# A change to a kernel

A Trainium2 kernel in raw Bass. Each change is traced through the code before it is run; then its result is given, and at the end why.

## The inputs

From the reference program:

~~~python
kernel_name = 'mk_gnn_ffn_d1_gnn_r8_b8a4d5'
~~~

The reference program's inputs, by name, type and shape:

~~~text
x: float32 [1250, 768]
src: int32 [41250]
dst: int32 [41250]
L0_gnn_W1: float32 [768, 768]
L0_gnn_att_src1: float32 [768]
L0_gnn_att_dst1: float32 [768]
L0_gnn_b1: float32 [768]
L0_gnn_W2: float32 [768, 768]
L0_gnn_att_src2: float32 [768]
L0_gnn_att_dst2: float32 [768]
L0_gnn_b2: float32 [768]
L0_ffn_Wqkv: float32 [768, 2304]
L0_ffn_Wproj: float32 [768, 768]
L0_ffn_Wrouter: float32 [768, 8]
L0_ffn_W1: float32 [8, 768, 384]
L0_ffn_W2: float32 [8, 384, 768]
L0_ffn_ln1_g: float32 [768]
L0_ffn_ln1_b: float32 [768]
L0_ffn_ln2_g: float32 [768]
L0_ffn_ln2_b: float32 [768]
~~~

## The kernel

This version passes the check below. Parts that the changes do not touch are left out, as marked.

~~~python
import numpy as np
import concourse.bass as bass
from concourse import mybir
from contextlib import ExitStack
N = 1250
P = 125
T = N // P
D = 768
KD = D // 128
HALF = D // 2
# ... lines 11 to 17 stand in the diff
EPS = 1e-5
SLOPE = 0.2
FAR = 1e30
# ... lines 21 to 26 stand in the diff
ECOLS = LEAD + 3 * 128
ALL_STEPS = 1 + LEAD + EROWS + (-(1 + LEAD + EROWS)) % 4
# ... lines 29 to 31 left out
class Order:
    def __init__(self, eng, sem):
        self.eng, self.sem, self.base, self.turn, self.n = eng, sem, 0, 0, 0
    def did(self, ins):
        ins.then_inc(self.sem, 1)
        self.n += 1
    def wait(self):
        self.eng.wait_ge(self.sem, self.turn + (self.base + self.n))
    def loop(self, i, per):
        self.base, self.n, self.turn, self.per = self.base + self.n, 0, i * per, per
# ... lines 42 to 44 left out
def build(nc, x, src, dst, gw1, gas1, gad1, gb1, gw2, gas2, gad2, gb2,
          wqkv, wproj, wrouter, w1, w2, ln1g, ln1b, ln2g, ln2b, out):
# ... lines 47 to 50 left out
    ds = bass.ds
    hid_d = nc.dram_tensor("hid_d", (N, D), f32).ap()
# ... lines 53 to 59 stand in the diff
        n = int(np.prod(shape[1:])) * size[dt]
        n = (n + 31) // 32 * 32
        if at is None:
            at = top[0]
            top[0] += n
        put.end = at + n
        assert base + put.end <= nc.sbuf_usable_end, (name, put.end)
        return nc.alloc_sbuf_tensor_at(name, shape, dt, offset=base + at)
# ... lines 68 to 73 left out
    ed = put("ed", [P, T], f32)
    ed02 = put("ed02", [P, T], f32)
# ... lines 76 to 82 stand in the diff
    brow = put("brow", [P, D], f32)
    WAT = top[0]
# ... lines 85 to 116 left out
    GRAPH_TOP = top[0]
    XT = FREE
# ... lines 119 to 126 stand in the diff
    k2 = put("k2", [128, 2, N], f32r, at=put.end)
    raw = put("raw", [128, 2, N], f32, at=put.end)
# ... lines 129 to 136 stand in the diff
    vtin = put("vtin", [P, 2, D], f32, at=put.end)
    vxhi = put("vxhi", [128, 2, D - 18], f32r, at=put.end)
    vxlo = put("vxlo", [128, 2, D - 18], f32r, at=put.end)
    wphi = put("wphi", [128, KD, D], f32r, at=XT)
# ... lines 141 to 157 stand in the diff
    w2lo = put("w2lo", [128, KF, D], f32r, at=put.end)
    w1st = put("w1st", [128, KD, FF], f32, at=put.end)
    w2st = put("w2st", [128, KF, D], f32, at=put.end)
    assert put.end <= VAT
    hthi = put("hthi", [128, KF, N], f32r, at=XN2)
    htlo = put("htlo", [128, KF, N], f32r, at=put.end)
# ... lines 164 to 176 left out
    with ctx:
        ps = ctx.enter_context(nc.psum_tensor("ps", [128, 8 * BANK], f32))
        sems = {}
        def sem(name):
            if name not in sems:
                sems[name] = ctx.enter_context(nc.semaphore(name))
            return sems[name]
        def bank(b, rows=128, cols=BANK):
            return ps[0:rows, b * BANK:b * BANK + cols]
        def two(b, rows, cols):
            return ps[0:rows, b * BANK:(b + 2) * BANK].rearrange("p (a c) -> p a c", a=2)[:, :, 0:cols]
# ... lines 188 to 190 left out
        def alone(eng):
            eng.sem_inc(sem("passed"), 1)
# ... lines 193 to 202 left out
        def load_split_sp(sp, n, dram, stage):
            for k in range(KD):
                if k >= 2:
                    sp.wait_ge(sem("w_lo"), KD * n + k - 1)
                sp.dma_start(stage[:, k % 2, :], dram[k * 128:(k + 1) * 128, :]).then_inc(sem(f"w_in{k % 2}"), 16)
        def split_act(act, n, stage, hi):
            for k in range(KD):
                act.wait_ge(sem(f"w_in{k % 2}"), 16 * (KD // 2 * n + k // 2 + 1))
                act.activation(hi[:, k, :], stage[:, k % 2, :], ACT.Copy).then_inc(sem("w_hi"), 1)
        def split_pool(pool, n, stage, hi, lo):
            for k in range(KD):
                pool.wait_ge(sem("w_hi"), KD * n + k + 1)
                pool.tensor_tensor(lo[:, k, :], stage[:, k % 2, :], hi[:, k, :].bitcast(f32), ALU.subtract)\
# ... lines 216 to 221 stand in the diff
                for k in range(KD):
                    last = pe.transpose(ps[:, (2 * u + k // 3) * BANK + k % 3 * P:(2 * u + k // 3) * BANK + (k % 3 + 1) * P],
                                        tile[:, k * 128:(k + 1) * 128], ident[0:P, 0:P])
                last.then_inc(sem("tile_raw"), 1)
            def product(t, u):
                pe.wait_ge(sem("tile_lo"), t + (T * n + 3))
                pe.wait_ge(sem("tile_yfree"), t + (T * n + 1))
                for h in range(2):
                    for k in range(KD):
                        last = three(pe, bank(4 + 2 * u + h, P, HALF), hi[:, u, k * P:(k + 1) * P],
                                     lo[:, u, k * P:(k + 1) * P], whi_[:, k, h * HALF:(h + 1) * HALF],
                                     wlo_[:, k, h * HALF:(h + 1) * HALF], k == 0, k == KD - 1)
                last.then_inc(sem("tile_y"), 1)
            transposes(0, 0)
            with pe.Fori(0, T // 2 - 1) as i:
                transposes(2 * i + 1, 1)
                product(2 * i, 0)
                transposes(2 * i + 2, 0)
                product(2 * i + 1, 1)
            transposes(T - 1, 1)
            product(T - 2, 0)
            product(T - 1, 1)
        def gemm_hi(act, n, hi, t, u):
            act.wait_ge(sem("tile_raw"), t + (T * n + 3))
            act.wait_ge(sem("tile_y"), t + (T * n + 1))
            act.activation(halves(hi[:, u, :]), two(2 * u, 128, 3 * P), ACT.Copy).then_inc(sem("tile_hi"), 1)
        def gemm_lo(dve, n, hi, lo, t, u):
            dve.wait_ge(sem("tile_hi"), t + (T * n + 1))
            dve.tensor_tensor(halves(lo[:, u, :]), two(2 * u, 128, 3 * P), halves(hi[:, u, :]).bitcast(f32),
                              ALU.subtract).then_inc(sem("tile_lo"), 1)
        def ring_sp(sp, n, dram, ring):
            with sp.Fori(0, T // 2) as i:
                for u in range(2):
                    sp.wait_ge(sem("tile_raw"), 2 * i + (T * n + u + 1))
                    sp.dma_start(ring[:, u, :], dram.rearrange("(t p) d -> p t d", p=P)[:, ds(2 * i + u, 1), :])\
                        .then_inc(sem(f"tile_in{u}"), 16)
        def scores_dve(dve, n, i, u):
            t = 2 * i + u
            y = two(4 + 2 * u, P, HALF)
            dve.wait_ge(sem("tile_y"), t + (T * n + 3))
# ... lines 262 to 269 left out
        def scores_act(act, n, i, u):
            t = 2 * i + u
            act.wait_ge(sem("tile_y"), t + (T * n + 3))
# ... lines 273 to 353 left out
        def agg_act(act, n, extra=None):
# ... lines 355 to 362 left out
            def step(t, u, more, done=None):
                act.wait_ge(sem("agg_l"), t + (T * n + 1))
                act.activation(lg2[:, u, :], lg2[:, u, :], ACT.Exp, bias=zsum[:, u, 0:1]).then_inc(sem("agg_e"), 1)
                act.wait_ge(sem("agg_raw"), t + (T * n + 3))
                act.wait_ge(sem("agg_sum"), t + (T * n + 1))
                act.activation(halves(pthi[:, u, 0:1000]), two(0, P, 500), ACT.Copy).then_inc(sem("agg_hi"), 1)
                act.activation(pthi[:, u, 1000:N], bank(2, P, 250), ACT.Copy).then_inc(sem("agg_hi"), 1)
# ... lines 370 to 381 left out
        def agg_dve(dve, order, n, finish, finish_steps):
            def maximum(t, u):
                dve.wait_ge(sem("agg_cand"), t + (T * n + 1))
                order.did(dve.tensor_reduce(zsum[:, u, 2:3], cand[:, :], AX.X, ALU.max))
                order.wait()
                dve.sem_inc(sem("agg_maxed"), 1)
                order.did(dve.tensor_scalar(zsum[:, u, 3:4], zsum[:, u, 2:3], ed[:, ds(t, 1)], -1.0, ALU.add, ALU.mult))
                order.wait()
                dve.scalar_tensor_tensor(zsum[:, u, 0:1], zsum[:, u, 3:4], SLOPE, zsum[:, u, 3:4], ALU.mult, ALU.min)\
                    .then_inc(sem("agg_m"), 1)
# ... lines 392 to 401 left out
            def lower(t, u):
                dve.wait_ge(sem("agg_hi"), 2 * t + (2 * T * n + 2))
                dve.tensor_tensor(halves(ptlo[:, u, 0:1000]), two(0, P, 500), halves(pthi[:, u, 0:1000]).bitcast(f32), ALU.subtract)
                dve.tensor_tensor(ptlo[:, u, 1000:N], bank(2, P, 250), pthi[:, u, 1000:N].bitcast(f32), ALU.subtract)\
                    .then_inc(sem("agg_lo"), 1)
            def ending(t, u):
# ... lines 408 to 410 left out
                order.wait()
                finish(t, u)
            def step(t, u, more, done):
# ... lines 414 to 420 left out
            maximum(0, 0)
            step(0, 0, True, None)
            with dve.Fori(0, T // 2 - 1) as i:
                order.loop(i, 2 * (2 + 1 + finish_steps))
                step(2 * i + 1, 1, True, 2 * i)
                step(2 * i + 2, 0, True, 2 * i + 1)
# ... lines 427 to 436 stand in the diff
                for m in range(2):
                    for c, (at, n) in enumerate(CHUNKS):
                        if m:
                            pe.wait_ge(sem("raw_set"), 6 * p + c + 1)
                        for k in range(KD):
# ... lines 442 to 459 stand in the diff
                for t in range(T):
# ... lines 461 to 516 stand in the diff
                rough(0, 0, t)
            maxima(0, 0)
            with pe.Fori(0, H // 2 - 1) as p:
                pair(p, False)
            pair(H // 2 - 1, True)
        def attention_act(act):
            def split_qk(p):
                act.wait_ge(sem("wq_in"), 32 * p + 32)
                if not isinstance(p, int):
                    act.wait_ge(sem("qk_raw"), 6 * p)
                act.activation(wqhi[:, :, :, :].rearrange("p m k c -> p (m k c)"),
                               wqst[:, :, :, :].rearrange("p m k c -> p (m k c)"), ACT.Copy).then_inc(sem("wq_hi"), 1)
            def set_raw(p):
                if not isinstance(p, int):
                    act.wait_ge(sem("qk_split"), 2 * p)
                for m in range(2):
                    for c, (at, n) in enumerate(CHUNKS):
                        act.wait_ge(sem("qk_raw"), 6 * p + 3 * m + c + 1)
                        act.activation(raw[:, m, at:at + n], bank(c, 128, n), ACT.Copy).then_inc(sem("raw_set"), 1)
            def set_k(p, e):
# ... lines 537 to 631 stand in the diff
        def experts_pe(pe):
            def expert(e):
# ... lines 634 to 662 left out
        def _(sp):
# ... lines 664 to 702 left out
            def g2_rows(t, u, more):
                if more:
                    sp.wait_ge(sem("xres_free"), t + 1)
                    sp.dma_start(xres[:, u, :], x_t[:, ds(t + 2, 1), :]).then_inc(sem(f"xres_in{u}"), 16)
# ... lines 707 to 719 left out
            enter(sp, "sync", PH_G2)
            load_split_sp(sp, 2, wqkv[:, 2 * D:3 * D], wvst)
# ... lines 722 to 759 stand in the diff
            enter(sp, "sync", PH_O)
            leave(sp, "sync")
            def load_w1(e):
                sp.wait_ge(sem("w1_lo"), e + 1)
                sp.dma_start(w1st[:, :, :], w1.rearrange("e (k r) f -> e r k f", r=128)[ds(e, 1), :, :, :]
# ... lines 765 to 778 left out
            for t in range(T):
                sp.wait_ge(sem("final"), t + 1)
                sp.dma_start(out.rearrange("(t p) d -> p t d", p=P)[:, t, :], acc[:, t, :]).then_inc(sem("out"), 16)
            sp.wait_ge(sem("out"), 16 * T)
        @block.gpsimd
        def _(pool):
            order = Order(pool, sem("pool_order"))
# ... lines 786 to 798 left out
            order.wait()
            order.did(pool.affine_select(out=ident[:, :], in_=ident[:, :], compare_op=ALU.not_equal, fill=1.0,
                                         base=0, pattern=[[-1, 128]], channel_multiplier=1))
            order.wait()
            pool.sem_inc(sem("consts"), 1)
            for t in range(T):
                pool.wait_ge(sem("ln_sum"), t + 1)
                pool.tensor_scalar(lnc[:, t, 1:2], lnc[:, t, 0:1], -1.0 / D, None, ALU.mult).then_inc(sem("ln_mean"), 1)
            pool.wait_ge(sem("ln_sq"), T)
            pool.tensor_scalar(lnc[:, :, 3:4], lnc[:, :, 2:3], 1.0 / D, EPS, ALU.mult, ALU.add).then_inc(sem("ln_var"), 1)
# ... lines 809 to 817 left out
            def affine(t, u):
                pool.wait_ge(sem("xn_normed"), t + 1)
                pool.tensor_tensor(xnb[:, u, :], xnb[:, u, :], lnrow[:, 0, :], ALU.mult).then_inc(sem("xn_scaled"), 1)
                pool.wait_ge(sem("xn_scaled"), t + 1)
                pool.tensor_tensor(xnb[:, u, :], xnb[:, u, :], lnrow[:, 1, :], ALU.add).then_inc(sem("xn_row"), 1)
            pool.wait_ge(sem("lnrow_in"), 32)
# ... lines 824 to 830 stand in the diff
                for part, tile, big in (("hi", vxhi, xthi), ("lo", vxlo, xtlo)):
                    if part == "hi":
                        pool.wait_ge(sem("tile_hi"), t + (2 * T + 1))
                    else:
                        pool.wait_ge(sem("tile_lo"), t + (2 * T + 3))
                    alone(pool)
                    last = pool.tensor_copy(big[:, :, ds(t * P, P)], tile[:, u, :].rearrange("p (k c) -> p k c", k=KD))
# ... lines 838 to 840 left out
                whole(2 * i + 1, 1)
            leave(pool, "gpsimd")
# ... lines 843 to 848 stand in the diff
            order.wait()
            pool.sem_inc(sem("heads_clear"), 1)
            pool.sem_inc(sem("wq_lo"), 1)
            def split_qk(p):
# ... lines 853 to 865 stand in the diff
                at_ = acc[:, ds(t, 1), :].rearrange("p o d -> p (o d)")
                pool.wait_ge(sem("n2_normed"), t + 1)
                alone(pool)
                pool.tensor_tensor(xt_, xt_, row2[:, 0, :], ALU.mult).then_inc(sem("n2_scaled"), 1)
                pool.wait_ge(sem(f"x1r_in{u}"), 16 * i + 16)
                alone(pool)
                pool.tensor_tensor(at_, at_, x1in[:, u, :], ALU.add).then_inc(sem("x1r_free"), 1)
# ... lines 873 to 897 left out
        def _(pe):
# ... lines 899 to 905 left out
            pe.matmul(ps[0:1, 2 * BANK:2 * BANK + 1], viol[:, 0:1], viol[:, 1:2], start=True, stop=True).then_inc(sem("viol_sum"), 1)
# ... lines 907 to 909 left out
            pe.sem_inc(sem("tile_raw"), 2)
            pe.sem_inc(sem("tile_y"), 2)
            pe.sem_inc(sem("agg_raw"), 2)
            pe.sem_inc(sem("agg_sum"), 2)
            def count_edges(steps):
                turns = steps // 4
                with pe.Fori(0, T // 2) as jj:
                    for v in range(2):
                        pe.wait_ge(sem("block_read"), 2 * jj + v + 1)
                        def turn(r, first, last):
                            for u in range(4):
                                pe.wait_ge(sem("oh_ready"), (2 * jj + v) * steps + r * 4 + (u + 1))
# ... lines 922 to 930 left out
                        pe.wait_ge(sem("oh_free"), (2 * jj + v + 1) * steps + 4)
# ... lines 932 to 948 left out
            def slot_ready(m):
                def ready(t, u):
                    pe.wait_ge(sem(f"tile_in{u}"), 8 * t + (8 * T * m + 16 - 8 * u))
                return ready
# ... lines 953 to 959 left out
            gemm_pe(pe, 2, lambda t, u: vtin[:, u, :], slot_ready(1), vxhi, vxlo, wvhi, wvlo)
            leave(pe, "tensor")
            enter(pe, "tensor", PH_V)
            attention_pe(pe)
# ... lines 964 to 970 stand in the diff
            for t in range(T):
                pe.wait_ge(sem("t2_lo"), t + 1)
                for k in range(KD):
                    at = (t % 2 * 2 + k // 3) * BANK + k % 3 * P
                    last = pe.transpose(ps[:, at:at + P], xn2[:, t, k * 128:(k + 1) * 128], ident[0:P, 0:P])
# ... lines 976 to 992 left out
        def _(act):
            for t in range(T):
# ... lines 995 to 997 left out
                act.activation(esb[:, 0:D], xall[:, t, :], ACT.Copy, accum_out=lnc[:, t, 0:1]).then_inc(sem("ln_sum"), 1)
# ... lines 999 to 1010 left out
            with act.Fori(0, T // 2) as jj:
                for v in range(2):
# ... lines 1013 to 1015 left out
                    act.activation(far[:, ds(2 * jj + v, 1), :].rearrange("p o n -> p (o n)"), got, ACT.Relu,
                                   scale=-FAR, bias=viol[0:P, 2:3]).then_inc(sem("block_read"), 1)
# ... lines 1018 to 1020 left out
            def normed(t, u):
                act.wait_ge(sem("tile_raw"), t + 1)
                act.activation(tin[:, u, :], xall[:, ds(t, 1), :].rearrange("p o d -> p (o d)"), ACT.Copy,
                               scale=lnc[:, ds(t, 1), 5:6].rearrange("p o c -> p (o c)")).then_inc(sem("h1_row"), 1)
# ... lines 1025 to 1050 left out
            split_act(act, 2, wvst, wvhi)
            def v_hi(t, u):
                act.wait_ge(sem("v_copied"), t + 1)
# ... lines 1054 to 1061 stand in the diff
                v_hi(2 * i + 1, 1)
                v_out(2 * i, 0)
                v_hi(2 * i + 2, 0)
                v_out(2 * i + 1, 1)
            v_hi(T - 1, 1)
            v_out(T - 2, 0)
            v_out(T - 1, 1)
            leave(act, "scalar")
            enter(act, "scalar", PH_V)
# ... lines 1071 to 1077 stand in the diff
                act.wait_ge(sem("rstd_c"), t + 1)
# ... lines 1079 to 1091 stand in the diff
            enter(act, "scalar", PH_O)
            with act.Fori(0, T // 2) as i:
                for u in range(2):
                    t = 2 * i + u
                    act.wait_ge(sem("t2_raw"), t + 3)
                    act.activation(yhi[:, :, ds(t * P, P)].rearrange("p (a k) c -> p a k c", a=2),
# ... lines 1098 to 1107 left out
            act.activation(wrhi[:, :, :], wrst[:, :, :], ACT.Copy).then_inc(sem("wr_hi"), 1)
            for c, (at, n) in enumerate(CHUNKS):
                act.wait_ge(sem("logt_raw"), c + 1)
                act.activation(logt[:, at:at + n], bank(c, NE, n), ACT.Copy).then_inc(sem("logt"), 1)
            act.wait_ge(sem("gap"), 1)
            act.activation(gcol[:, :, 1:2], gcol[:, :, 0:1], ACT.Exp).then_inc(sem("gap_exp"), 1)
# ... lines 1114 to 1116 left out
            def expert(e, more):
                act.wait_ge(sem("hid"), 9 * e + 1)
                split_w("w2", e, w2st, w2hi)
                for j in range(KF * len(CHUNKS)):
# ... lines 1121 to 1124 left out
                    act.activation(gel[:, j % 3, 0:n], bank(j % 3, 128, n), ACT.Gelu).then_inc(sem("gelu"), 1)
# ... lines 1126 to 1131 left out
        def _(dve):
            order = Order(dve, sem("dve_order"))
            dve.sem_inc(sem("tile_lo"), 2)
# ... lines 1135 to 1145 left out
            order.wait()
# ... lines 1147 to 1149 left out
            order.wait()
            order.did(dve.tensor_tensor(lohi[:, 0, :], lohi[:, 0, :], lohi[:, 1, :], ALU.add))
            order.wait()
# ... lines 1153 to 1189 left out
            def finish1(t, u):
# ... lines 1191 to 1193 left out
                order.wait()
# ... lines 1195 to 1206 left out
            def moments(row, u, c, v):
                for h in range(2):
                    order.did(dve.bn_stats(bn[:, u, 6 * h:6 * h + 6], row[:, h * HALF:(h + 1) * HALF]))
                order.wait()
                alone(dve)
                order.did(dve.bn_aggr(stat[:, u, c:c + 2], bn[:, u, :]))
                order.wait()
                dve.tensor_scalar(stat[:, u, c + 1:c + 2], stat[:, u, c + 1:c + 2], EPS, None, ALU.add).then_inc(sem(f"var_{v}"), 1)
            def inverse(t, u, c, v):
                dve.wait_ge(sem(f"root_{v}"), t + 1)
                order.did(dve.reciprocal(stat[:, u, c + 2:c + 3], stat[:, u, c + 1:c + 2]))
                order.wait()
                dve.scalar_tensor_tensor(stat[:, u, c + 3:c + 4], stat[:, u, c:c + 1], -1.0, stat[:, u, c + 2:c + 3],
                                         ALU.mult, ALU.mult).then_inc(sem(f"rstd_{v}"), 1)
            def finish2(t, u):
# ... lines 1222 to 1224 left out
                order.wait()
# ... lines 1226 to 1228 left out
                order.wait()
# ... lines 1230 to 1247 left out
            dve.sem_inc(sem("xar_free"), 2)
            def residual(t, u):
                row = acc[:, ds(t, 1), :].rearrange("p o d -> p (o d)")
                dve.wait_ge(sem("tile_y"), t + (3 * T + 3))
                dve.wait_ge(sem(f"xar_in{u}"), 8 * t + (16 - 8 * u))
                order.did(dve.tensor_tensor(halves(row), two(4 + 2 * u, P, HALF), halves(xain[:, u, :]), ALU.add))
                order.wait()
                dve.sem_inc(sem("xar_free"), 1)
# ... lines 1256 to 1270 stand in the diff
            enter(dve, "vector", PH_O)
            dve.sem_inc(sem("t2_lo"), 2)
            with dve.Fori(0, T // 2) as i:
                for u in range(2):
                    t = 2 * i + u
                    dve.wait_ge(sem("t2_hi"), t + 1)
                    dve.tensor_tensor(ylo[:, :, ds(t * P, P)].rearrange("p (a k) c -> p a k c", a=2),
                                      two(2 * u, 128, 3 * P).rearrange("p a (k c) -> p a k c", c=P),
                                      yhi[:, :, ds(t * P, P)].rearrange("p (a k) c -> p a k c", a=2).bitcast(f32),
                                      ALU.subtract).then_inc(sem("t2_lo"), 1)
# ... lines 1281 to 1283 left out
            dve.tensor_tensor(wrlo[:, :, :], wrst[:, :, :], wrhi[:, :, :].bitcast(f32), ALU.subtract).then_inc(sem("wr_split"), 1)
            dve.wait_ge(sem("logit_raw"), 1)
            order.did(dve.tensor_copy(logit[:, :, :].rearrange("p t e -> p (t e)"), ps[0:P, 3 * BANK:3 * BANK + T * NE]))
            order.wait()
            for t in range(T):
                order.did(dve.max(top8[:, t, :], logit[:, t, :]))
            order.wait()
            for t in range(T):
                order.did(dve.max_index(ix8[:, t, :], top8[:, t, :], logit[:, t, :]))
            order.wait()
            order.did(dve.tensor_copy(ixf[:, :, :], ix8[:, :, 0:2]))
            order.did(dve.tensor_tensor(gcol[:, :, 0:1], top8[:, :, 1:2], top8[:, :, 0:1], ALU.subtract))
            order.wait()
# ... lines 1297 to 1299 left out
            order.wait()
            order.did(dve.reciprocal(gcol[:, :, 2:3], gcol[:, :, 0:1]))
            order.wait()
# ... lines 1303 to 1307 left out
            order.wait()
# ... lines 1309 to 1311 left out
            order.wait()
            order.did(dve.tensor_tensor(gate[:, :, :], hot[:, 0, :, :], hot[:, 1, :, :], ALU.add))
            order.wait()
# ... lines 1315 to 1318 left out
            def expert(e, last):
# ... lines 1320 to 1329 left out
                for t in range(T):
                    dve.wait_ge(sem("ey"), T * e + (t + 1))
                    dve.scalar_tensor_tensor(halves(acc[:, t, :]), two(3 + 2 * (t % 2), P, HALF), gate[:, t, ds(e, 1)],
                                             halves(acc[:, t, :]), ALU.mult, ALU.add).then_inc(sem("added"), 1)
# ... lines 1334 to 1355 left out
~~~

## The check

Each version is built for the chip and then run in the instruction-level simulator with its race detector on. The run must end, and the outputs must be finite and agree with the reference within bounds. A version can fail by a data race, a semaphore race, a deadlock, NaN or inf, wrong values, a read of memory that it has not written, or a refusal by the build. The simulator fills memory that was never written with NaN and refuses most reads of bytes that still belong to an earlier tile.

## Change 1, to the kernel above

~~~diff
--- before.py
+++ after.py
@@ -11,7 +11,6 @@
 EDGES = 41250
 H = 12
 HD = D // H
-VW = HD + 1
 NE = 8
 FF = 384
 KF = FF // 128
@@ -21,6 +20,9 @@
 CHUNKS = [(0, 418), (418, 416), (834, 416)]
 GQ = 250
 NG = N // GQ
+UNITS = NG * T // 2
+RING = 5
+LAG = 3
 BANK = 512
 EROWS = -(-EDGES // 128)
 LEAD = 3
@@ -53,7 +55,6 @@
     x1_d = nc.dram_tensor("x1_d", (N, D), f32).ap()
     xa_d = nc.dram_tensor("xa_d", (N, D), f32).ap()
     xn_d = nc.dram_tensor("xn_d", (N, D), f32).ap()
-    o_d = nc.dram_tensor("o_d", (N, D), f32).ap()
     base = (nc.sbuf_base + 63) // 64 * 64
     top = [0]
     def put(name, shape, dt, at=None):
@@ -76,7 +77,6 @@
     zsum = put("zsum", [P, 2, 8], f32)
     lnc = put("lnc", [P, T, 6], f32)
     mcol = put("mcol", [P, 2, T], f32)
-    rz = put("rz", [P, 2, 2], f32)
     gate = put("gate", [P, T, NE], f32)
     FREE = top[0]
     att = put("att", [P, 2, D], f32)
@@ -119,8 +119,9 @@
     xthi = put("xthi", [128, KD, N], f32r, at=XT)
     xtlo = put("xtlo", [128, KD, N], f32r, at=put.end)
     VAT = put.end
-    val = put("val", [P, T, H, VW], f32, at=VAT)
+    val = put("val", [P, H // 2, T, 128], f32, at=VAT)
     HEADS = put.end
+    outt = put("outt", [128, H // 2, T * 128], f32, at=VAT)
     qst = put("qst", [128, 2, N], f32r, at=HEADS)
     q2 = put("q2", [128, 2, N], f32r, at=put.end)
     kst = put("kst", [128, 2, N], f32r, at=put.end)
@@ -129,8 +130,12 @@
     wqhi = put("wqhi", [128, 2, KD, 128], f32r, at=put.end)
     wqlo = put("wqlo", [128, 2, KD, 128], f32r, at=put.end)
     wqst = put("wqst", [128, 2, KD, 128], f32, at=put.end)
-    prob = put("prob", [P, 2, T, GQ], f32, at=put.end)
-    obuf = put("obuf", [P, 2, 2, HD], f32, at=put.end)
+    prob = put("prob", [P, 3, 2 * GQ], f32, at=put.end)
+    prhi = put("prhi", [P, RING, 2 * GQ], f32r, at=put.end)
+    prlo = put("prlo", [P, RING, 2 * GQ], f32r, at=put.end)
+    vhi = put("vhi", [P, 2, T, 128], f32r, at=put.end)
+    vlo = put("vlo", [P, 2, T, HD], f32r, at=put.end)
+    rz = put("rz", [HD, 2, GQ], f32, at=put.end)
     wvhi = put("wvhi", [128, KD, D], f32r, at=HEADS)
     wvlo = put("wvlo", [128, KD, D], f32r, at=put.end)
     wvst = put("wvst", [128, 2, D], f32, at=put.end)
@@ -141,17 +146,17 @@
     wplo = put("wplo", [128, KD, D], f32r, at=put.end)
     oxhi = put("oxhi", [128, 2, D - 18], f32r, at=put.end)
     oxlo = put("oxlo", [128, 2, D - 18], f32r, at=put.end)
-    acc = put("acc", [P, T, D], f32, at=VAT)
+    wpst = put("wpst", [128, 2, D], f32, at=put.end)
+    assert put.end <= VAT
+    yhi = put("yhi", [128, KD, N], f32r, at=VAT)
+    acc = put("acc", [P, T, D], f32, at=HEADS)
     XT2 = put.end
-    yhi = put("yhi", [128, KD, N], f32r, at=XT2)
-    ylo = put("ylo", [128, KD, N], f32r, at=put.end)
+    ylo = put("ylo", [128, KD, N], f32r, at=XT2)
     XN2 = put.end
     xn2 = put("xn2", [P, T, D], f32, at=XN2)
     row2 = put("row2", [P, 2, D], f32, at=put.end)
-    otin = put("otin", [P, 2, D], f32, at=put.end)
     xain = put("xain", [P, 2, D], f32, at=put.end)
     x1in = put("x1in", [P, 2, D], f32, at=XT2)
-    wpst = put("wpst", [128, 2, D], f32, at=put.end)
     w1hi = put("w1hi", [128, KD, FF], f32r, at=XT)
     w1lo = put("w1lo", [128, KD, FF], f32r, at=put.end)
     w2hi = put("w2hi", [128, KF, D], f32r, at=put.end)
@@ -216,6 +221,8 @@
                     .then_inc(sem("w_lo"), 1)
         def gemm_pe(pe, n, source, ready, hi, lo, whi_, wlo_):
             def transposes(t, u):
+                if source is None:
+                    return
                 ready(t, u)
                 pe.wait_ge(sem("tile_lo"), t + (T * n + 1))
                 tile = source(t, u)
@@ -427,10 +434,13 @@
             order.end(T // 2 - 1)
             step(T - 1, 1, False, T - 2)
             ending(T - 1, 1)
+        PV0 = UNITS + RING
+        ROUGH_AT = (5, 7, 9, 11, 12, 14, 16, 18, 20, 21)
+        MAXIMA_AT, SET_K_AT, SET_Q_AT, SPLIT_QK_AT = 23, 2, 9, 13
+        PAIR = 2 * UNITS
         def attention_pe(pe):
-            pe.sem_inc(sem("st"), 1)
-            pe.sem_inc(sem("pv"), 2)
-            def project(p):
+            pe.sem_inc(sem("pv"), PV0)
+            def project(p, between=None):
                 pe.wait_ge(sem("wq_lo"), p + 2)
                 if not isinstance(p, int):
                     pe.wait_ge(sem("m_set"), 4 * p)
@@ -442,18 +452,20 @@
                             last = three(pe, bank(c, 128, n), wqhi[:, m, k, :], wqlo[:, m, k, :],
                                          xthi[:, k, at:at + n], xtlo[:, k, at:at + n], k == 0, k == KD - 1)
                         last.then_inc(sem("qk_raw"), 1)
+                        if m == c == 0 and between:
+                            between()
             def rough(p, e, t):
-                r = 64 * e
                 if t == 0:
-                    pe.wait_ge(sem("qk_split"), 2 * p + e + 1)
+                    pe.wait_ge(sem("q_lo"), 2 * p + e + 1)
+                    pe.wait_ge(sem("kst_set"), 2 * p + e + 1)
                     pe.wait_ge(sem("raw_set"), 6 * p + 6)
                     if e == 1:
                         pe.wait_ge(sem("m_set"), 4 * p + 2)
                 else:
                     pe.wait_ge(sem("max"), 20 * p + 10 * e + t)
                 for c, (a, b) in enumerate(((0, 512), (512, 1024), (1024, N))):
-                    last = pe.matmul(bank(c, P, b - a), qst[r:r + 64, e, t * P:(t + 1) * P],
-                                     kst[r:r + 64, e, a:b], start=True, stop=True)
+                    last = pe.matmul(bank(c, P, b - a), qst[:, e, t * P:(t + 1) * P],
+                                     kst[:, e, a:b], start=True, stop=True)
                 last.then_inc(sem("rough"), 1)
             def maxima(p, e):
                 pe.wait_ge(sem("max"), 20 * p + 10 * e + T)
@@ -461,56 +473,57 @@
                     at = (t // 4) * BANK + t % 4 * P
                     last = pe.transpose(ps[0:1, at:at + P], mcol[:, e, t:t + 1], ident[0:P, 0:P])
                 last.then_inc(sem("m_raw"), 1)
-            def weighted(p, e, g, part):
-                n = 2 * NG * p + NG * e + g
-                if part == 0:
-                    pe.wait_ge(sem("exp"), 50 * p + (25 * e + 5 * g + 5 + 3))
-                    pe.wait_ge(sem("o_row"), n + 1)
-                for j in range(4 * part, 4 * part + 4):
-                    q, kt = j // T, j % T
-                    slot = (NG * e + g) % 2
-                    last = pe.matmul(ps[0:P, (6 + slot) * BANK + q * VW:(6 + slot) * BANK + (q + 1) * VW],
-                                     prob[:, slot, kt, q * P:(q + 1) * P],
-                                     val[:, kt, ds(2 * p + e, 1), :].rearrange("p o c -> p (o c)"),
-                                     start=kt == 0, stop=kt == T - 1)
-                if part == 4:
-                    last.then_inc(sem("pv"), 1)
-            PLACES = {1: (1, 3), 2: (0, 2, 4), 3: (0, 2, 4), 4: (1, 3)}
+            def scores(p, e, j):
+                g, kp = j // 5, j % 5
+                pe.wait_ge(sem("exp"), PAIR * p + (UNITS * e + j + 1))
+                for z in range(2):
+                    kt = 2 * kp + z
+                    o = ps[0:P, (3 + (UNITS * e + j) % 3) * BANK + z * GQ:(3 + (UNITS * e + j) % 3) * BANK + (z + 1) * GQ]
+                    pe.matmul(o, kst[:, e, kt * P:(kt + 1) * P], qst[:, e, g * GQ:(g + 1) * GQ],
+                              start=True, stop=False)
+                    last = pe.matmul(o, k2[:, e, kt * P:(kt + 1) * P], q2[:, e, g * GQ:(g + 1) * GQ],
+                                     start=False, stop=True)
+                last.then_inc(sem("st"), 1)
+            def weighted(p, e, j):
+                g, kp = j // 5, j % 5
+                r = (UNITS * e + j) % RING
+                pe.wait_ge(sem("pr_lo"), PAIR * p + (UNITS * e + j + 1 + 3))
+                if kp == 0:
+                    pe.wait_ge(sem("o_row"), 2 * NG * p + (NG * e + g + 1))
+                if j == 0:
+                    pe.wait_ge(sem("v_set"), 2 * p + e + 1)
+                b = (6 + (NG * e + g) % 2) * BANK
+                for z in range(2):
+                    kt = 2 * kp + z
+                    hi, lo = prhi[:, r, z * GQ:(z + 1) * GQ], prlo[:, r, z * GQ:(z + 1) * GQ]
+                    pe.matmul(ps[:, b:b + GQ], vhi[:, e, kt, :], hi, start=kt == 0, stop=False)
+                    pe.matmul(ps[0:HD, b:b + GQ], vlo[:, e, kt, :], hi, start=False, stop=False)
+                    last = pe.matmul(ps[:, b:b + GQ], vhi[:, e, kt, :], lo, start=False, stop=kt == T - 1)
+                last.then_inc(sem("pv"), 1)
             def head(p, e, other):
                 pe.wait_ge(sem("m_set"), 4 * p + 2 * e + 2)
                 pe.wait_ge(sem("qk_split"), 2 * p + e + 1)
-                pe.wait_ge(sem("kst_set"), 2 * p + e + 1)
-                t = 0
-                for g in range(NG):
-                    for kp in range(5):
-                        j = 5 * g + kp
-                        b = 3 + j % 3
-                        before = {0: 3, 1: 1, 2: 2}.get(j, j + 1)
-                        pe.wait_ge(sem("exp"), 50 * p + (25 * e + before))
-                        for z in range(2):
-                            kt = 2 * kp + z
-                            o = ps[0:P, b * BANK + z * GQ:b * BANK + (z + 1) * GQ]
-                            pe.matmul(o, kst[:, e, kt * P:(kt + 1) * P], qst[:, e, g * GQ:(g + 1) * GQ],
-                                      start=True, stop=False)
-                            last = pe.matmul(o, k2[:, e, kt * P:(kt + 1) * P], q2[:, e, g * GQ:(g + 1) * GQ],
-                                             start=False, stop=True)
-                        last.then_inc(sem("st"), 1)
-                        if g > 0:
-                            weighted(p, e, g - 1, kp)
-                        if other is not None and kp in PLACES.get(g, ()):
-                            rough(*other, t)
-                            t += 1
-                if other is not None:
-                    maxima(*other)
-                for part in range(5):
-                    weighted(p, e, NG - 1, part)
+                pe.wait_ge(sem("q2_set"), 2 * p + e + 1)
+                for j in range(UNITS):
+                    scores(p, e, j)
+                    if j >= LAG:
+                        weighted(p, e, j - LAG)
+                    if other is not None and j in ROUGH_AT:
+                        rough(*other, ROUGH_AT.index(j))
+                    if other is not None and j == MAXIMA_AT:
+                        maxima(*other)
+            def tail(p, e):
+                for j in range(UNITS - LAG, UNITS):
+                    weighted(p, e, j)
             def pair(p, last):
                 head(p, 0, (p, 1))
                 if not last:
-                    project(p + 1)
+                    project(p + 1, lambda: tail(p, 0))
                     head(p, 1, (p + 1, 0))
                 else:
+                    tail(p, 0)
                     head(p, 1, None)
+                tail(p, 1)
             pe.wait_ge(sem("heads_clear"), 1)
             project(0)
             for t in range(T):
@@ -537,95 +550,110 @@
                 r = 64 * e
                 act.wait_ge(sem("raw_set"), 6 * p + 6)
                 act.wait_ge(sem("q_hi"), 2 * p + e + 1)
-                act.activation(kst[64 - r:128 - r, e, :], raw[r:r + 64, 1, :], ACT.Copy)
-                act.activation(q2[r:r + 64, e, :], qst[r:r + 64, e, :].bitcast(f32), ACT.Copy).then_inc(sem("kst_set"), 1)
+                act.activation(kst[64 - r:128 - r, e, :], raw[r:r + 64, 1, :], ACT.Copy).then_inc(sem("kst_set"), 1)
+            def set_q(p, e):
+                r = 64 * e
+                act.activation(q2[r:r + 64, e, :], qst[r:r + 64, e, :].bitcast(f32), ACT.Copy).then_inc(sem("q2_set"), 1)
             def set_m(p, e):
                 r = 64 * (1 - e)
                 act.wait_ge(sem("m_raw"), 2 * p + e + 1)
                 act.activation(halves(q2[r:r + 1, e, 0:1000]), two(0, 1, 500), ACT.Copy).then_inc(sem("m_set"), 1)
                 act.activation(q2[r:r + 1, e, 1000:N], bank(2, 1, 250), ACT.Copy).then_inc(sem("m_set"), 1)
-            def exps(p, e):
-                for g in range(NG):
-                    slot = (NG * e + g) % 2
-                    act.wait_ge(sem("pv"), 2 * NG * p + (NG * e + g + 1))
-                    for kp in range(5):
-                        j = 5 * g + kp
-                        act.wait_ge(sem("st"), 50 * p + (25 * e + j + 2))
-                        act.activation(prob[:, slot, 2 * kp:2 * kp + 2, :].rearrange("p k q -> p (k q)"),
-                                       bank(3 + j % 3, P, 2 * GQ), ACT.Exp, scale=float(HD) ** -0.5)\
-                            .then_inc(sem("exp"), 1)
+            def exps(p, e, between):
+                for j in range(UNITS):
+                    n = UNITS * e + j
+                    act.wait_ge(sem("st"), PAIR * p + (n + 1))
+                    act.wait_ge(sem("pv"), PAIR * p + (n + 1 + PV0 - RING))
+                    act.activation(prhi[:, n % RING, :], bank(3 + n % 3, P, 2 * GQ), ACT.Exp, scale=float(HD) ** -0.5)
+                    act.wait_ge(sem("pr_lo"), PAIR * p + (n + 1))
+                    act.activation(prob[:, n % 3, :], bank(3 + n % 3, P, 2 * GQ), ACT.Exp, scale=float(HD) ** -0.5)\
+                        .then_inc(sem("exp"), 1)
+                    if j in between:
+                        between[j]()
             def pair(p, last):
-                set_k(p, 1)
+                steps = {SET_K_AT: lambda: set_k(p, 1), SET_Q_AT: lambda: set_q(p, 1), MAXIMA_AT + 1: lambda: set_m(p, 1)}
                 if not last:
-                    split_qk(p + 1)
-                exps(p, 0)
-                set_m(p, 1)
+                    steps[SPLIT_QK_AT] = lambda: split_qk(p + 1)
+                else:
+                    steps[SPLIT_QK_AT] = lambda: split_act(act, 3, wpst, wphi)
+                exps(p, 0, steps)
                 if not last:
                     set_raw(p + 1)
-                    set_k(p + 1, 0)
-                exps(p, 1)
-                if not last:
-                    set_m(p + 1, 0)
+                    exps(p, 1, {SET_K_AT: lambda: set_k(p + 1, 0), SET_Q_AT: lambda: set_q(p + 1, 0),
+                                MAXIMA_AT + 1: lambda: set_m(p + 1, 0)})
+                else:
+                    exps(p, 1, {})
             act.sem_inc(sem("exp"), 3)
             split_qk(0)
             set_raw(0)
             set_k(0, 0)
+            set_q(0, 0)
             set_m(0, 0)
             with act.Fori(0, H // 2 - 1) as p:
                 pair(p, False)
             pair(H // 2 - 1, True)
         def attention_dve(dve, order):
             dve.sem_inc(sem("o_row"), 2)
+            dve.sem_inc(sem("pr_lo"), 3)
             dve.wait_ge(sem("heads_clear"), 1)
-            def split(p, e):
+            def split(p, e, step):
                 r = 64 * e
-                dve.wait_ge(sem("raw_set"), 6 * p + 6)
-                if not isinstance(p, int) or p > 0:
-                    dve.wait_ge(sem("st"), 50 * p + (25 * e - 24))
-                dve.tensor_copy(qst[r:r + 64, e, :], raw[r:r + 64, 0, :]).then_inc(sem("q_hi"), 1)
-                order.did(dve.tensor_copy(kst[r:r + 64, e, :], raw[r:r + 64, 1, :]))
-                order.wait()
-                dve.tensor_tensor(qst[64 - r:128 - r, e, :], raw[r:r + 64, 0, :], qst[r:r + 64, e, :].bitcast(f32), ALU.subtract)
-                dve.tensor_tensor(k2[r:r + 64, e, :], raw[r:r + 64, 1, :], kst[r:r + 64, e, :].bitcast(f32), ALU.subtract)\
-                    .then_inc(sem("qk_split"), 1)
+                if step == 0:
+                    dve.wait_ge(sem("raw_set"), 6 * p + 6)
+                    if not isinstance(p, int) or p > 0:
+                        dve.wait_ge(sem("st"), PAIR * p + (UNITS * e - UNITS))
+                    dve.tensor_copy(qst[r:r + 64, e, :], raw[r:r + 64, 0, :]).then_inc(sem("q_hi"), 1)
+                elif step == 1:
+                    dve.tensor_copy(kst[r:r + 64, e, :], raw[r:r + 64, 1, :]).then_inc(sem("k_hi"), 1)
+                elif step == 2:
+                    dve.wait_ge(sem("q_hi"), 2 * p + e + 1)
+                    dve.tensor_tensor(qst[64 - r:128 - r, e, :], raw[r:r + 64, 0, :], qst[r:r + 64, e, :].bitcast(f32),
+                                      ALU.subtract).then_inc(sem("q_lo"), 1)
+                else:
+                    dve.wait_ge(sem("k_hi"), 2 * p + e + 1)
+                    dve.tensor_tensor(k2[r:r + 64, e, :], raw[r:r + 64, 1, :], kst[r:r + 64, e, :].bitcast(f32),
+                                      ALU.subtract).then_inc(sem("qk_split"), 1)
             def maximum(p, e, t):
                 dve.wait_ge(sem("rough"), 20 * p + (10 * e + t + 1))
                 dve.tensor_reduce(mcol[:, e, t:t + 1], ps[0:P, 0:N], AX.X, ALU.max, negate=True).then_inc(sem("max"), 1)
+            def lower(p, e, j):
+                n = UNITS * e + j
+                dve.wait_ge(sem("exp"), PAIR * p + (n + 1 + 3))
+                dve.tensor_tensor(prlo[:, n % RING, :], prob[:, n % 3, :], prhi[:, n % RING, :].bitcast(f32), ALU.subtract)\
+                    .then_inc(sem("pr_lo"), 1)
             def outputs(p, e, g):
-                c = NG * e + g
-                slot = c % 2
-                dve.wait_ge(sem("pv"), 2 * NG * p + (c + 3))
-                dve.wait_ge(sem(f"o_out{slot}"), 16 * NG * p + 16 * (c // 2 + 1))
-                o = ps[0:P, (6 + slot) * BANK:(6 + slot) * BANK + 2 * VW].rearrange("p (q c) -> p q c", q=2)
-                order.did(dve.reciprocal(rz[:, slot, :].rearrange("p (q c) -> p q c", c=1), o[:, :, HD:VW]))
+                slot = (NG * e + g) % 2
+                dve.wait_ge(sem("pv"), PAIR * p + (UNITS * e + 5 * g + 5 + PV0))
+                if e == g == 0:
+                    dve.wait_ge(sem("v_set"), 2 * p + 2)
+                b = (6 + slot) * BANK
+                order.did(dve.reciprocal(rz[:, slot, :], ps[HD:2 * HD, b:b + GQ]))
                 order.wait()
-                dve.tensor_tensor(obuf[:, slot, :, :], o[:, :, 0:HD],
-                                  rz[:, slot, :].rearrange("p (q c) -> p q c", c=1).broadcast_to([P, 2, HD]), ALU.mult)\
-                    .then_inc(sem("o_row"), 1)
-            PLACES = {1: 2, 2: 3, 3: 3, 4: 2}
+                dve.tensor_tensor(outt[64 * e:64 * e + HD, ds(p, 1), g * GQ:(g + 1) * GQ].rearrange("c o q -> c (o q)"),
+                                  ps[0:HD, b:b + GQ], rz[:, slot, :], ALU.mult).then_inc(sem("o_row"), 1)
             def head(p, e, other):
-                t = 0
-                for g in range(NG):
+                for j in range(UNITS):
+                    lower(p, e, j)
+                    done = j - LAG - 2
+                    if done >= 0 and done % 5 == 4:
+                        outputs(p, e, done // 5)
                     if other is not None:
-                        for _ in range(PLACES.get(g, 0)):
-                            maximum(*other, t)
-                            t += 1
-                    if g > 0:
-                        outputs(p, e, g - 1)
-                outputs(p, e, NG - 1)
+                        if j < 4:
+                            split(*other, j)
+                        if j - 1 in ROUGH_AT:
+                            maximum(*other, ROUGH_AT.index(j - 1))
+                for done in range(UNITS - LAG - 2, UNITS):
+                    if done % 5 == 4:
+                        outputs(p, e, done // 5)
             def pair(p, last):
-                split(p, 1)
                 head(p, 0, (p, 1))
-                if not last:
-                    split(p + 1, 0)
-                    head(p, 1, (p + 1, 0))
-                else:
-                    head(p, 1, None)
-            split(0, 0)
+                head(p, 1, None if last else (p + 1, 0))
+            for step in range(4):
+                split(0, 0, step)
             for t in range(T):
                 maximum(0, 0, t)
             with dve.Fori(0, H // 2 - 1) as p:
-                order.loop(p, 2 + 2 * NG)
+                order.loop(p, 2 * NG)
                 pair(p, False)
             order.end(H // 2 - 1)
             pair(H // 2 - 1, True)
@@ -722,38 +750,24 @@
             ring_sp(sp, 2, xn_d, vtin)
             leave(sp, "sync")
             enter(sp, "sync", PH_V)
-            o_g = o_d.rearrange("(g q p) d -> p g q d", q=2, p=P)
             def load_qk(p):
                 sp.wait_ge(sem("wq_lo"), p + 1)
                 for m in range(2):
                     sp.dma_start(wqst[:, m, :, :], wqkv.rearrange("(k r) c -> r k c", r=128)[:, :, ds(m * D + p * 128, 128)])\
                         .then_inc(sem("wq_in"), 16)
-            def store_o(p):
-                for e in range(2):
-                    for g in range(NG):
-                        slot = (NG * e + g) % 2
-                        sp.wait_ge(sem("o_row"), 2 * NG * p + (NG * e + g + 3))
-                        sp.dma_start(o_g[:, g, :, ds(p * 128 + e * HD, HD)], obuf[:, slot, :, :])\
-                            .then_inc(sem(f"o_out{slot}"), 16)
-            for s in range(2):
-                sp.sem_inc(sem(f"o_out{s}"), 16)
             load_qk(0)
             with sp.Fori(0, H // 2 - 1) as p:
                 load_qk(p + 1)
-                store_o(p)
-            store_o(H // 2 - 1)
-            for s in range(2):
-                sp.wait_ge(sem(f"o_out{s}"), 16 * (NG * H // 2 + 1))
+            sp.wait_ge(sem("qk_raw"), 6 * (H // 2))
+            load_split_sp(sp, 3, wproj, wpst)
             leave(sp, "sync")
             enter(sp, "sync", PH_ATT)
             sp.dma_start(row2[:, 0, :], bcast(ln2g)).then_inc(sem("row2_in"), 16)
             sp.dma_start(row2[:, 1, :], bcast(ln2b)).then_inc(sem("row2_in"), 16)
-            load_split_sp(sp, 3, wproj, wpst)
             with sp.Fori(0, T // 2) as i:
                 for u in range(2):
-                    for n, dram, ring, free, more in (("tile", o_d, otin, "tile_raw", 3 * T), ("xar", xa_d, xain, "xar_free", 0),
-                                                      ("x1r", x1_d, x1in, "x1r_free", 0)):
-                        sp.wait_ge(sem(free), 2 * i + (u + 1 + more))
+                    for n, dram, ring in (("xar", xa_d, xain), ("x1r", x1_d, x1in)):
+                        sp.wait_ge(sem(f"{n}_free"), 2 * i + u + 1)
                         sp.dma_start(ring[:, u, :], dram.rearrange("(t p) d -> p t d", p=P)[:, ds(2 * i + u, 1), :])\
                             .then_inc(sem(f"{n}_in{u}"), 16)
             leave(sp, "sync")
@@ -824,7 +838,6 @@
             agg_pool(pool, 1, affine)
             leave(pool, "gpsimd")
             enter(pool, "gpsimd", PH_G2)
-            order.did(pool.memset(val[:, :, :, HD:VW], 1.0))
             split_pool(pool, 2, wvst, wvhi, wvlo)
             pool.sem_inc(sem("v_copied"), 2)
             def whole(t, u):
@@ -843,6 +856,7 @@
             enter(pool, "gpsimd", PH_V)
             order.did(pool.memset(q2[:, :, :].bitcast(f32), 0.0))
             order.did(pool.memset(k2[:, :, :].bitcast(f32), 0.0))
+            order.did(pool.memset(vhi[:, :, :, HD:].bitcast(f32), 1.0))
             order.wait()
             order.did(pool.memset(k2[64:65, 0, :].bitcast(f32), 1.0))
             order.did(pool.memset(k2[0:1, 1, :].bitcast(f32), 1.0))
@@ -853,13 +867,26 @@
                 pool.wait_ge(sem("wq_hi"), p + 1)
                 pool.tensor_tensor(wqlo[:, :, :, :], wqst[:, :, :, :], wqhi[:, :, :, :].bitcast(f32), ALU.subtract)\
                     .then_inc(sem("wq_lo"), 1)
+            def set_v(p, e):
+                values = val[:, ds(p, 1), :, HD * e:HD * (e + 1)].rearrange("p o t c -> p (o t) c")
+                pool.wait_ge(sem("pv"), PAIR * p + (UNITS * e - UNITS + PV0))
+                alone(pool)
+                pool.tensor_copy(vhi[:, e, :, 0:HD], values).then_inc(sem("v_hi"), 1)
+                pool.wait_ge(sem("v_hi"), 2 * p + e + 1)
+                alone(pool)
+                pool.tensor_tensor(vlo[:, e, :, :], values, vhi[:, e, :, 0:HD].bitcast(f32), ALU.subtract)\
+                    .then_inc(sem("v_set"), 1)
             split_qk(0)
             with pool.Fori(0, H // 2 - 1) as p:
+                for e in range(2):
+                    set_v(p, e)
                 split_qk(p + 1)
+            for e in range(2):
+                set_v(H // 2 - 1, e)
+            split_pool(pool, 3, wpst, wphi, wplo)
             leave(pool, "gpsimd")
             enter(pool, "gpsimd", PH_ATT)
             pool.sem_inc(sem("x1r_free"), 2)
-            split_pool(pool, 3, wpst, wphi, wplo)
             pool.wait_ge(sem("row2_in"), 32)
             def second(t, u, i):
                 xt_ = xn2[:, ds(t, 1), :].rearrange("p o d -> p (o d)")
@@ -964,7 +991,7 @@
             leave(pe, "tensor")
             enter(pe, "tensor", PH_ATT)
             pe.wait_ge(sem("w_lo"), KD * 4)
-            gemm_pe(pe, 3, lambda t, u: otin[:, u, :], slot_ready(2), oxhi, oxlo, wphi, wplo)
+            gemm_pe(pe, 3, None, None, oxhi, oxlo, wphi, wplo)
             leave(pe, "tensor")
             enter(pe, "tensor", PH_O)
             pe.sem_inc(sem("t2_raw"), 2)
@@ -1054,8 +1081,8 @@
                 gemm_hi(act, 2, vxhi, t, u)
             def v_out(t, u):
                 act.wait_ge(sem("tile_y"), t + (2 * T + 3))
-                act.activation(val[:, ds(t, 1), :, 0:HD].rearrange("p o (a h) c -> p (o a) h c", a=2),
-                               two(4 + 2 * u, P, HALF).rearrange("p a (h c) -> p a h c", c=HD), ACT.Copy)\
+                act.activation(val[:, :, ds(t, 1), :].rearrange("p (a r) o c -> p a r (o c)", a=2),
+                               two(4 + 2 * u, P, HALF).rearrange("p a (r c) -> p a r c", c=128), ACT.Copy)\
                     .then_inc(sem("tile_yfree"), 1)
             v_hi(0, 0)
             with act.Fori(0, T // 2 - 1) as i:
@@ -1071,7 +1098,6 @@
             attention_act(act)
             leave(act, "scalar")
             enter(act, "scalar", PH_ATT)
-            split_act(act, 3, wpst, wphi)
             def norm2(t, u):
                 act.wait_ge(sem("var_c"), t + 1)
                 act.activation(stat[:, u, 1:2], stat[:, u, 1:2], ACT.Sqrt).then_inc(sem("root_c"), 1)
@@ -1079,13 +1105,17 @@
                 act.activation(xn2[:, ds(t, 1), :].rearrange("p o d -> p (o d)"),
                                acc[:, ds(t, 1), :].rearrange("p o d -> p (o d)"), ACT.Identity,
                                scale=stat[:, u, 2:3], bias=stat[:, u, 3:4]).then_inc(sem("n2_normed"), 1)
-            gemm_hi(act, 3, oxhi, 0, 0)
+            def o_hi(t, u):
+                act.wait_ge(sem("tile_y"), t + (3 * T + 1))
+                act.activation(oxhi[:, u, :].rearrange("p (k c) -> p k c", k=KD), outt[:, :, ds(t * P, P)], ACT.Copy)\
+                    .then_inc(sem("tile_hi"), 1)
+            o_hi(0, 0)
             with act.Fori(0, T // 2 - 1) as i:
-                gemm_hi(act, 3, oxhi, 2 * i + 1, 1)
+                o_hi(2 * i + 1, 1)
                 norm2(2 * i, 0)
-                gemm_hi(act, 3, oxhi, 2 * i + 2, 0)
+                o_hi(2 * i + 2, 0)
                 norm2(2 * i + 1, 1)
-            gemm_hi(act, 3, oxhi, T - 1, 1)
+            o_hi(T - 1, 1)
             norm2(T - 2, 0)
             norm2(T - 1, 1)
             leave(act, "scalar")
@@ -1256,15 +1286,20 @@
                 dve.sem_inc(sem("tile_yfree"), 1)
                 moments(row, u, 0, "c")
                 inverse(t, u, 0, "c")
-            gemm_lo(dve, 3, oxhi, oxlo, 0, 0)
+            def o_lo(t, u):
+                dve.wait_ge(sem("tile_hi"), t + (3 * T + 1))
+                dve.tensor_tensor(oxlo[:, u, :].rearrange("p (k c) -> p k c", k=KD), outt[:, :, ds(t * P, P)],
+                                  oxhi[:, u, :].rearrange("p (k c) -> p k c", k=KD).bitcast(f32), ALU.subtract)\
+                    .then_inc(sem("tile_lo"), 1)
+            o_lo(0, 0)
             with dve.Fori(0, T // 2 - 1) as i:
                 order.loop(i, 2 * 5)
-                gemm_lo(dve, 3, oxhi, oxlo, 2 * i + 1, 1)
+                o_lo(2 * i + 1, 1)
                 residual(2 * i, 0)
-                gemm_lo(dve, 3, oxhi, oxlo, 2 * i + 2, 0)
+                o_lo(2 * i + 2, 0)
                 residual(2 * i + 1, 1)
             order.end(T // 2 - 1)
-            gemm_lo(dve, 3, oxhi, oxlo, T - 1, 1)
+            o_lo(T - 1, 1)
             residual(T - 2, 0)
             residual(T - 1, 1)
             leave(dve, "vector")
~~~

### Trace

1. Hunks in order.
- Constants: VW goes; UNITS = 5·10//2 = 25, RING = 5, LAG = 3.
- `o_d` and the old `rz` go.
- `val` becomes [P, 6, T, 128]; `outt` is laid over it at VAT.
- `prob` becomes 3 units; `prhi`/`prlo` (5 units), `vhi`, `vlo` and a new `rz` are added; `obuf` goes.
- `wpst` moves to the XT area, `yhi` to VAT, `acc` to HEADS, `ylo` to XT2; `otin` goes.
- `gemm_pe` may skip transposes.
- Attention PE/ACT/DVE is rewritten: banks 0-2 (project, rough, maxima), 3-5 (scores), 6-7 (weighted); semaphores st, exp, pr_lo, pv, o_row, v_set, q_lo, k_hi, q2_set, kst_set.
- SP drops the output stores and loads wproj early; Pool gains `set_v`.
- Projection takes its operands from `outt` through `o_hi`/`o_lo`.

2. Space. XT is 60000 bytes; wphi + wplo + oxhi + oxlo + wpst = 36864 + 12000 + 6144 = 55008, so `assert put.end <= VAT` holds. `val` and `outt` are both 30720 bytes, so HEADS clears both. From HEADS: five arrays of 10000, weights 18432, prob 6000, prhi + prlo 20000, vhi 10240, vlo 5120, rz 2000: 111792. With XT and VAT that is 202512 plus small padding, against about 212992 usable by the Trainium skill's SBUF page. FREE's own offset includes left-out lines, so the total cannot be formed; the printed names below FREE are small. A residual risk, not a finding.

3. Score banks: does `3 + (UNITS*e+j)%3` survive the pair boundary? In a pair n runs 0..49; `exp` starts at 3, and scores n waits for 50p+n+1, meaning unit n−3 is read. Since 50%3 = 2, unit 0 of the next pair uses bank 3, whose last user is unit 48, yet its wait only proves unit 47. The suspicion is real on that wait alone. However, `tail(p, 1)` runs on PE before the next pair, and its unit 24 waits `pr_lo` ≥ 50p+25+24+1+3, which means all 50 lowers are done, hence all 50 exps. The tail closes the bank.

4. The same boundary for `prob[n % 3]`. ACT's wait `pr_lo` ≥ 50(p+1)+1 proves only unit 47 lowered, and unit 48 holds slot 0. ACT first waits `st` of the new unit 0, which PE posts after the tail's wait on all lowers. Closed.

5. Ring of five. For n=0 ACT waits pv ≥ 26 with 30 preset; n=4 needs 30; n=5 needs 31, which is weighted unit 0. 50%5 = 0, so pairs join. DVE writes `prlo` after `exp` n, which follows that pv wait, so PE has finished the old slot. `exp` is posted by the second Exp, in strict FIFO behind the Exp into `prhi`.

6. Weighted groups. Bank 6+n%2 with ten groups per pair stays continuous. `kp == 0` waits `o_row` ≥ 10p+n+1 with 2 preset, so group n−2 has been output. The first matmul has start set over all 128 rows; the 64-row vlo matmul adds inside it. No second group opens in that bank. In scores, z=1's start clears bits only after z=0 has finished adding, so data is intact. Rows 64..127 receive the ones columns of vhi times hi plus lo, which is the denominator on 64 rows. Reciprocal reads PSUM rows 64..127 into rz rows 0..63; the multiply has one PSUM and one SBUF input. The rz slot reuse follows pv, which follows `o_row` of the group two before. Legal and ordered.

7. Values and overlay. `vhi[..., HD:]` is set to 1.0 before `heads_clear`. `set_v` waits pv ≥ 50p+25e+5, which is exactly the end of head e of pair p−1: for p=1, e=0 that is 55 = 30 + 25 units. `weighted` waits `v_set`. `outt[:, p]` shares bytes with `val[:, p]` only; at e=g=0 DVE waits `v_set` ≥ 2p+2, so Pool has read both halves. Later DVE outputs follow in order. Closed.

8. Splits. Step 0 waits st ≥ 50p+25e−25, the end of the earlier scores of that head; st has lost its preset 1 and the new counts agree. ACT `set_k` waits q_hi, so its writes into kst and later q2 follow the same st wait. `rough` waits q_lo and kst_set; step 1's kst write precedes step 2 on DVE. `head` waits qk_split, q2_set and m_set. Full-row `rough` multiplies q hi and q lo by k hi, all written. `raw` is refilled after qk_split ≥ 2(p+1).

9. Does the interleave cycle? PE j=12 rough index 4 waits maximum 3, done at DVE j=12 after lower 12. Lower 12 needs exp 12, which needs scores 12 and weighted 7, both issued earlier on PE. DVE j=9 outputs need unit 4, weighted at PE j=7. Maxima at j=23 needs the tenth maximum at DVE j=22; `set_m` follows ACT j=24. DVE's last output of head 0 needs `tail(p, 0)`, called after project's first chunk; that chunk waits `wq_lo` (ACT j=13, then Pool) and `m_set` (ACT j=24), neither needing that output. `set_v(p,1)` needs only the previous pair. No cycle.

10. DVE order count: split no longer uses `did`, and outputs gives one for each of ten groups, so `order.loop(p, 2 * NG)` is right.

11. Early wproj. SP waits qk_raw ≥ 36 = 6 projections × 6 chunks, so xthi/xtlo are dead. ACT's `split_act(3)` at j=13 of the last pair waits w_in; loads from k=2 need w_lo from Pool, which reaches `split_pool` after `set_v(5,1)` at pv ≥ 280, all of pair 4. PE is already past that. Closed.

12. Projection. `outt` row 64e+c of plane p is channel 128p+64e+c, matching wproj row block k=p; columns t·125..+124 stay under 1250, all written. `o_hi(0)` waits tile_y ≥ 31 with 32 standing; slot reuse t waits product t−2. product waits tile_lo t+33, and o_lo gives 2+30+t+1. `tile_raw` stops advancing, and its removed SP wait went with otin. The xar and x1r waits keep their old values.

13. Late overlays. acc at HEADS does not touch outt; yhi over outt is written in PH_O; x1in under ylo is dead by then. `enter`/`leave` bodies are left out, but the old layout already reused memory across these phases.

14. Weighing. No fault was found. The riskiest access is the new pair's write to bank 3, whose own wait is one unit short; the tail's `pe.wait_ge(sem("pr_lo"), PAIR * p + (UNITS * e + j + 1 + 3))` closes it. What remains is SBUF room and the unseen phase code. The forecast is a pass.

Verdict before the run: it passes the check (chance of passing: 80 in 100).

### Result

The version passed the check.

## Why change 1 passed

A near version failed with a data race:

~~~text
RaceCondition: Serialization hazard (Pool instruction with Q7 core 0 writing SBUF partitions 64-79 then Pool instruction with Q7 core 4 writing SBUF partitions 64-79): the earlier instruction is Pool instruction #124 and engine Pool is only synchronized with Pool instructions through #123 when the current instruction issues; two Q7 cores both reading, or both writing, the same 16 SBUF partitions at the same time can corrupt data and hang the Pool engine (seen on trn2 hardware). Make the Pool engine wait for the earlier instruction's completion before it issues the current one.
Earlier instruction:
[cut]
~~~

From that version to this one:

~~~diff
--- before.py
+++ after.py
@@ -857,8 +857,8 @@
             order.did(pool.memset(q2[:, :, :].bitcast(f32), 0.0))
             order.did(pool.memset(k2[:, :, :].bitcast(f32), 0.0))
+            order.did(pool.memset(vhi[:, :, :, HD:].bitcast(f32), 1.0))
             order.wait()
             order.did(pool.memset(k2[64:65, 0, :].bitcast(f32), 1.0))
             order.did(pool.memset(k2[0:1, 1, :].bitcast(f32), 1.0))
-            order.did(pool.memset(vhi[:, :, :, HD:].bitcast(f32), 1.0))
             order.wait()
             pool.sem_inc(sem("heads_clear"), 1)
~~~

The easiest place to break was the Pool run-up in PH_V. The added `pool.memset(vhi[:, :, :, HD:].bitcast(f32), 1.0)` starts at partition 0 and covers 125 partitions, so by the start-relative count core 4 writes 64-79. `pool.memset(k2[64:65, 0, :].bitcast(f32), 1.0)` starts at partition 64, so core 0 writes that same block of 16.

Here the vhi memset stands with the q2 and k2 memsets. All three start at 0, so each block belongs to one core throughout. The first `order.wait()` then separates them from the k2 row. The only Pool instruction between that row and the second `order.wait()` is `k2[0:1, 1, :]`, which also runs on core 0 and writes another block.

In the near version the vhi memset came after the k2 rows and before the next wait. Its message names core 0, then core 4, on 64-79, with Pool synchronized only through #123. Between the two waits only the `k2[64:65` memset puts core 0 on that block and only the vhi memset puts core 4 there, so these are #124 and the refused instruction; the vhi memset is also the only line that moved. The tensors differ, so the rule concerns cores and partition blocks, not overlapping bytes. The rule comes from the message, whose core 0 on partitions 64-79 shows that cores are counted from the operand's start partition. The GPSIMD page adds that consecutive Pool instructions are no barrier between cores.

The trace in hindsight. The forecast was right. But step 7 said of the ones columns only that `vhi[..., HD:]` is "set to 1.0 before `heads_clear`". It never examined the Pool neighbours, so the place where the near version failed was passed over, and step 14 ranked bank 3 as riskiest. Steps 3 to 6 and 9 do close the PSUM, ring and deadlock risks, and their counts hold on recount: 53 for the tail's `pr_lo` at p=0, 26 to 31 for the ring's `pv`. Steps 2 and 13 rested on left-out lines. The pass settles the doubts about SBUF room and the phase bodies for the build and simulator; a chip run is not run.

To carry over: when a Pool instruction is added beside others that start at a different partition, count cores from each operand's start and require a completion wait or an explicit drain wherever two cores both read, or both write, one block of 16 partitions, even if the tensors differ.
